# A change to a kernel

A Trainium2 kernel in raw Bass. Each change is traced through the code before it is run; then its result is given, and at the end why.

## The inputs

From the reference program:

~~~python
kernel_name = 'mk_prb_d1_jaxref_r4_421ae0'
_drawn_inputs = setup_inputs
def setup_inputs(seed: int=0):
    np.random.seed(seed)
    _w = jnp.asarray
    def _L0_attn_setup():
        import jax, jax.numpy as jnp
        import numpy as np
        D_MODEL = 256
        N_HEADS = 16
        HEAD_DIM = D_MODEL // N_HEADS
        BUCKET = 64
        key = jax.random.key(seed)
        k1, k2, k3 = jax.random.split(key, 3)
        B, T = (4, 1024)
        x = jax.random.normal(k1, (B, T, D_MODEL), dtype=jnp.float32)
        W_qkv = jax.random.normal(k2, (3 * D_MODEL, D_MODEL), dtype=jnp.float32) * D_MODEL ** (-0.5)
        W_out = jax.random.normal(k3, (D_MODEL, D_MODEL), dtype=jnp.float32) * D_MODEL ** (-0.5)
        return {'x': x, 'W_qkv': W_qkv, 'W_out': W_out}
    _L0_attn_in = _L0_attn_setup()
    def _L0_ffn_setup():
        import jax, jax.numpy as jnp
        import numpy as np
        BLOCK = 16
        _GRID = jnp.array([0.0, 0.5, 1.0, 1.5, 2.0, 3.0, 4.0, 6.0], dtype=jnp.float32)
        _MID = jnp.array([0.25, 0.75, 1.25, 1.75, 2.5, 3.5, 5.0], dtype=jnp.float32)
        def fp4_quant_dequant(x):
            shape = x.shape
            xb = x.reshape(shape[:-1] + (shape[-1] // BLOCK, BLOCK))
            scale = jnp.max(jnp.abs(xb), axis=-1, keepdims=True) / 6.0
            scale = jnp.maximum(scale, jnp.float32(1e-12))
            xn = xb / scale
            idx = jnp.searchsorted(_MID, jnp.abs(xn))
            q = _GRID[idx] * jnp.sign(xn) * scale
            return q.reshape(shape)
        def fp4_linear(x, w):
            xq = fp4_quant_dequant(x)
            wq = fp4_quant_dequant(w)
            return jnp.einsum('bsk,nk->bsn', xq, wq)
        key = jax.random.key(seed)
        k1, k2, k3, k4 = jax.random.split(key, 4)
        H, I = (256, 704)
        x = jax.random.normal(k1, (4, 1024, H), dtype=jnp.float32)
        w_gate = jax.random.normal(k2, (I, H), dtype=jnp.float32) * 0.02
        w_up = jax.random.normal(k3, (I, H), dtype=jnp.float32) * 0.02
        w_down = jax.random.normal(k4, (H, I), dtype=jnp.float32) * 0.02
        return {'x': x, 'w_gate': w_gate, 'w_up': w_up, 'w_down': w_down}
    _L0_ffn_in = _L0_ffn_setup()
    _d = {'L0_attn_x': _L0_attn_in['x'], 'L0_attn_W_qkv': _L0_attn_in['W_qkv'], 'L0_attn_W_out': _L0_attn_in['W_out'], 'L0_ffn_w_gate': _L0_ffn_in['w_gate'], 'L0_ffn_w_up': _L0_ffn_in['w_up'], 'L0_ffn_w_down': _L0_ffn_in['w_down']}
    _x0 = _d['L0_attn_x']
    _d['L0_attn_x'] = jax.random.normal(jax.random.fold_in(jax.random.key(seed), 1), (8, 2048, 256), dtype=_x0.dtype)
    del _x0
    return _d
def setup_inputs(seed=0):
    import zlib
    import numpy as np
    out = dict(_drawn_inputs(seed))
    spreads = {}
    factors = {}
    for name, (base, spread) in spreads.items():
        noise = np.random.default_rng([zlib.crc32(name.encode()), seed]).standard_normal(out[name].shape)
        drawn = base * np.exp(spread * noise) if base else spread * noise
        out[name] = jnp.asarray(drawn.astype(out[name].dtype))
    for name, factor in factors.items():
        out[name] = (out[name] * factor).astype(out[name].dtype)
    return out
~~~

## The kernel

This version passes the check below. Parts that the changes do not touch are left out, as marked.

~~~python
import concourse.bass as bass
from concourse import mybir
from contextlib import ExitStack
def linear_attention_fp4_ffn_block(nc, x, wqkv_t, wout_t, wgate, wup, wdown, out):
    fp32, fp16, bf16, i32, u16 = mybir.dt.float32, mybir.dt.float16, mybir.dt.bfloat16, mybir.dt.int32, mybir.dt.uint16
    ALU = mybir.AluOpType
    ACT = mybir.ActivationFunctionType
    AX = mybir.AxisListType
    ABSMAX = bass.bass_isa.ReduceOp.absmax
    P = 128
    NTOK, D = x.shape
    NT = NTOK // P
    NP = NT // 2
    HEADS, HD = 16, 16
    BUCKET = 64
    SEQ = 2048
    SEQ_TILES = SEQ // BUCKET
    KC = D // P
    HG = 2
    HH = HEADS // (2 * HG)
    VW = HH * HD
    CW = VW + HH
    SW = CW + HH
    F = wgate.shape[0]
    FH = F // 2
    BL = 16
    XB, FB = D // BL, F // BL
    HT = 2 * F // P
    FC = F // P
    FR = F - FC * P
    WR = 8
    WP = F // WR
    XS = 2.0 ** 11
    EPS = 1e-5
    SIX = 1.0 / 6.0
    TINY = 1e-12
    MSQ = float((0.185 * 2.0 ** 22) ** 0.5)
    MROUND = 563.0 * 8192.0 + 4096.0
    SIX_TIE = SIX * (1.0 + 2.5 * 2.0 ** -23)
    TIE = 1.0 - 2.0 ** -22
# ... lines 41 to 47 stand in the diff
        def sb(name, shape, dt=fp32):
            return ctx.enter_context(nc.sbuf_tensor(name, shape, dt))
        def pb(name):
            return ctx.enter_context(nc.psum_tensor(name, [P, 512], fp32))
        def sem(name):
            return ctx.enter_context(nc.semaphore(name))
        raw_qkv = sb("raw_qkv", [P, KC, 3 * D])
        raw_out = sb("raw_out", [P, KC, D])
        raw_gate = sb("raw_gate", [WP, WR, D])
        raw_up = sb("raw_up", [WP, WR, D])
        raw_down = sb("raw_down", [P, KC, F])
        w_qkv = sb("w_qkv", [P, 2, KC, 3 * D], fp16)
        w_out = sb("w_out", [P, 2, KC, D], fp16)
        w_gate = sb("w_gate", [P, 2, KC, F], fp16)
        w_up = sb("w_up", [P, 2, KC, F], fp16)
        w_down_cat = sb("w_down_cat", [P, HT, D], fp16)
# ... lines 64 to 69 left out
        q_cols = sb("q_cols", [P, KC, 3 * F], fp16)
# ... lines 71 to 82 left out
        ident16 = sb("ident16", [P, P], fp16)
# ... lines 84 to 89 left out
        xring = sb("xring", [P, XCH, 2, D])
# ... lines 91 to 118 left out
        xq_s = sb("xq_s", [P, 2, 2, D], fp16)
        xqt = sb("xqt", [P, 2, 2, D], fp16)
# ... lines 121 to 132 left out
        hq_s = q_flat[:, 0:4 * F].rearrange("p (t k) -> p t k", t=2)
        hqt = q_flat[:, 4 * F:4 * F + 2 * HT * P].rearrange("p (t m k) -> p t m k", t=2, k=P)
# ... lines 135 to 142 left out
        tr16 = trp[:, 0:2 * P].bitcast(fp16)
# ... lines 144 to 168 left out
        q_max = sem("q_max")
        q_shift = sem("q_shift")
        q_exp = sem("q_exp")
        kv_done = sem("kv_done")
        qt_tr = sem("qt_tr")
        qt_done = sem("qt_done")
        ctx_done = sem("ctx_done")
        snap_done = sem("snap_done")
        num_done = sem("num_done")
        att_step = sem("att_step")
        att_tr = sem("att_tr")
        att_split = sem("att_split")
# ... lines 181 to 194 stand in the diff
        o_step = sem("o_step")
        x_dram = x.rearrange("(q s n t p) d -> q n s p t d", s=2, t=2, p=BUCKET, n=SEQ_TILES // 2)
        out_dram = out.rearrange("(q s n t p) d -> q n s p t d", s=2, t=2, p=BUCKET, n=SEQ_TILES // 2)
        def after(t, per=1, nth=None):
            nth = per if nth is None else nth
            if isinstance(t, int):
                return 0 if t < 0 else NT * per if t >= NT else t * per + nth
            return t * per + nth
        def begun(t):
            return not isinstance(t, int) or t >= 0
        def is_tile(t):
            return not isinstance(t, int) or 0 <= t < NT
        def pairs_of(ap):
            return ap.rearrange("p (o b i) -> p o b i", o=1, i=1).broadcast_to([P, BL // 2, ap.shape[1], 2])
        def twice(ap):
            return ap.rearrange("p (b i) -> p b i", i=1).broadcast_to([P, ap.shape[1], 2])
        def over_pairs(ap):
            return ap.rearrange("p (o c) -> p o c", o=1).broadcast_to([P, BL // 2, ap.shape[1]])
        block = ctx.enter_context(nc.Block())
        @block.sync
        def _(sp):
            step_rows = WP // (BL // 2)
            for done, dst, src in ((w_in[0], raw_gate, wgate), (w_in[1], raw_up, wup)):
                rows = src.rearrange("(o i p b) k -> o p b i k", i=2, p=step_rows, b=WR // 2)
                for o in range(BL // 2):
                    sp.dma_start(dst[o * step_rows:(o + 1) * step_rows, :, :].rearrange("p (b i) k -> p b i k", i=2),
                                 rows[o]).then_inc(done, 16)
            for done, dst, src in ((w_in[2], raw_down, wdown.rearrange("(c p) k -> p c k", p=P)),
                                   (w_in[3], raw_qkv, wqkv_t.rearrange("(c p) n -> p c n", p=P)),
                                   (w_in[4], raw_out, wout_t.rearrange("(c p) n -> p c n", p=P))):
                sp.dma_start(dst[:, :, :], src).then_inc(done, 16)
            SP_N = SEQ_TILES // 2
            halves = [slice(s * BUCKET, (s + 1) * BUCKET) for s in range(2)]
            def load(q, n):
# ... lines 229 to 261 stand in the diff
            nc.gpsimd.memset(ident32[:, :], 0.0).then_inc(pool_zero, 1)
            nc.gpsimd.memset(mask[:, :, :], 1.0).then_inc(pool_zero, 1)
            nc.gpsimd.memset(neg_half[:, :], -0.5).then_inc(pool_zero, 1)
            nc.gpsimd.memset(zeros16[:, :], 0.0).then_inc(pool_zero, 1)
            nc.gpsimd.memset(vaug[:, :, :, :, :, :], 0.0).then_inc(pool_zero, 1)
            nc.gpsimd.memset(var_mul[:, :], 1.0 / D * XS ** -2).then_inc(pool_zero, 1)
            nc.gpsimd.memset(var_add[:, :], EPS * XS ** -2).then_inc(pool_zero, 1)
            pool.wait_ge(pool_zero, 7)
            nc.gpsimd.affine_select(out=ident32[:, :], in_=ident32[:, :], compare_op=ALU.not_equal, fill=1.0,
                                    base=0, pattern=[[-1, P]], channel_multiplier=1).then_inc(pool_zero, 1)
            for i, (cols, pat) in enumerate(((mask[:, :, 0:VW].rearrange("p f (h e) -> p f h e", e=HD), [[-VW, 2], [-HD, HH], [0, HD]]),
                                             (mask[:, :, VW:CW], [[-VW, 2], [-HD, HH]]))):
                nc.gpsimd.affine_select(out=cols, in_=cols, compare_op=ALU.is_ge, fill=0.0, base=0,
                                        pattern=pat, channel_multiplier=1).then_inc(pool_zero, 1)
                pool.wait_ge(pool_zero, 9 + 2 * i)
                nc.gpsimd.affine_select(out=cols, in_=cols, compare_op=ALU.is_ge, fill=0.0, base=HD - 1,
                                        pattern=[[-step, n] for step, n in pat], channel_multiplier=-1).then_inc(pool_zero, 1)
            pool.wait_ge(pool_zero, 12)
            nc.gpsimd.tensor_copy(ident16[:, :], ident32[:, :]).then_inc(consts, 1)
# ... lines 281 to 284 left out
            nc.gpsimd.tensor_tensor(minus16[:, :], zeros16[:, 0:P], ident16[:, :], ALU.subtract).then_inc(minus_ready, 1)
# ... lines 286 to 290 left out
            def rstd_of(t, par):
# ... lines 292 to 294 left out
                if begun(t - 2):
# ... lines 296 to 308 left out
            def step(n, d):
                k, par, odd = 2 * n + d, d, 1 - d
# ... lines 311 to 313 left out
            for n, (w, dst) in enumerate(((raw_qkv, w_qkv), (raw_out, w_out))):
# ... lines 315 to 328 left out
            with pool.Fori(2, NP - 2) as n:
                for d in range(2):
                    step(n, d)
            for n in range(NP - 2, NP + 2):
# ... lines 333 to 335 left out
        def _(act):
# ... lines 337 to 339 left out
            def high_rows(m):
                act.wait_ge(mat_step[m], 9)
                nc.scalar.activation(q_rows[0:WP, m, 0, :].rearrange("p (x b i) -> p x b i", i=2, b=XB),
                                     mat_mid[m][:, :].rearrange("p (x i b) -> p x b i", i=2, b=XB), ACT.Copy).then_inc(mat_hi[m], 1)
            def copy_rows(m):
                for part in range(2):
                    for c in range(KC):
# ... lines 347 to 349 left out
                        nc.scalar.activation((w_gate, w_up)[m][:, part, c, :].rearrange("k (p r) -> k r p", r=WR),
                                             src.rearrange("k (r p) -> k r p", r=WR), ACT.Copy).then_inc(prep_ev, 1)
            def mean_waits(n, d):
# ... lines 353 to 356 left out
                if begun(t - 1):
                    act.wait_ge(squares_done, after(t - 1))
                if begun(t - 2):
                    act.wait_ge(rstd_step, after(t - 2, 4))
            def mean_of(n, d):
# ... lines 362 to 364 left out
                nc.scalar.activation(scratch[:, :], xring[:, (n + d // 2) % XCH, d % 2, :], ACT.Copy, scale=-1.0 / D,
# ... lines 366 to 370 left out
            def squares_of(n, d):
# ... lines 372 to 374 left out
                nc.scalar.activation(scratch[:, :], xring[:, (n + d // 2) % XCH, d % 2, :], ACT.Square,
                                     bias=neg_mean[:, d % 2, :], accum_out=squares[:, d % 2, :])\
                    .then_inc(squares_done, 1)
            def normalise_waits(t):
# ... lines 379 to 381 left out
                if begun(t - 2):
                    act.wait_ge(xnt_tr, after(t - 2))
                if begun(t - 2):
                    act.wait_ge(xq_step, after(t - 2, 8, 6))
            def normalise(n, d):
                if not is_tile(2 * n + d):
                    return
                nc.scalar.activation(xn[:, d % 2, :], xring[:, (n + d // 2) % XCH, d % 2, :], ACT.Identity,
                                     bias=shift[:, d % 2, :], scale=rstd[:, d % 2, :]).then_inc(xn_done, 1)
            def split_xnt(t, par, part):
                if not is_tile(t):
                    return
                act.wait_ge((xnt_tr, xnt_less)[part], after(t))
                if part == 0 and begun(t - 2):
                    act.wait_ge(qkv_done, after(t - 2))
                nc.scalar.activation(xnt[:, par, part, :], tr32, ACT.Copy).then_inc(xnt_split, 1)
            def exp_k(t, par):
# ... lines 399 to 404 left out
                for s in range(2):
                    rows = slice(s * BUCKET, (s + 1) * BUCKET)
                    nc.scalar.activation(vaug[rows, par, :, :, s, 0:VW].rearrange("p g f e -> p (g f) e"),
                                         kv[rows, D:2 * D].rearrange("p (o e) -> p o e", e=VW), ACT.Copy,
                                         scale=2.0 ** -19).then_inc(kv_done, 1)
            def exp_q(t, par):
# ... lines 411 to 413 left out
                if begun(t - 2):
                    act.wait_ge(qt_tr, after(t - 2))
                nc.scalar.activation(qexp[:, par, :], qsh[:, par, :], ACT.Exp, scale=c_q[:, :]).then_inc(q_exp, 1)
            def copy_qt(t, par):
                if not is_tile(t):
                    return
                act.wait_ge(qt_tr, after(t))
                if begun(t - 2):
                    act.wait_ge(num_done, after(t - 2))
                nc.scalar.activation(qt[:, par, :], tr32, ACT.Copy).then_inc(qt_done, 1)
            def split_att(t, par, part):
                if not is_tile(t):
                    return
                act.wait_ge((att_tr, att_less)[part], after(t))
# ... lines 428 to 441 stand in the diff
                act.wait_ge(gu_done, after(t, 2, half + 1))
                if begun(t - 1):
# ... lines 444 to 478 stand in the diff
            step(-2, 0)
            step(-2, 1)
            for n, (w, dst) in enumerate(((raw_qkv, w_qkv), (raw_out, w_out))):
                act.wait_ge(factors, 8)
                nc.scalar.activation(dst[:, 0, :, :], w[:, :, :], ACT.Copy, scale=wscale[:, n:n + 1]).then_inc(proj_hi, 1)
                nc.scalar.activation(w[:, :, :], w[:, :, :], ACT.Copy, scale=wscale[:, n:n + 1]).then_inc(proj_hi, 1)
            step(-1, 0)
            high_rows(0)
            magic_w(2)
            copy_rows(0)
            high_rows(1)
# ... lines 490 to 492 left out
            for i, (dst, parts) in enumerate(((w_down_cat[:, 0:4, :], P), (w_down_cat[:, 4:8, :], P),
# ... lines 494 to 497 left out
                nc.scalar.activation(dst, src.rearrange("k (m n) -> k m n", n=D), ACT.Copy).then_inc(prep_ev, 1)
# ... lines 499 to 501 left out
            with act.Fori(2, NP - 2) as n:
                for d in range(2):
                    step(n, d)
            for n in range(NP - 2, NP + 2):
# ... lines 506 to 508 left out
        def _(dve):
# ... lines 510 to 559 left out
            def shift_q(t, par):
# ... lines 561 to 563 left out
                if begun(t - 2):
# ... lines 565 to 569 left out
            def snapshot(t):
# ... lines 571 to 573 left out
                if begun(t - 1):
# ... lines 575 to 579 left out
            def attention(t, par, part):
# ... lines 581 to 583 left out
                if part == 0:
                    dve.wait_ge(num_done, after(t))
                    if begun(t - 1):
# ... lines 587 to 595 left out
                if part == 3:
                    dve.wait_ge(att_step, after(t, 4, 3))
                    if begun(t - 2):
# ... lines 599 to 603 left out
            def gate_h(t, half, par):
# ... lines 605 to 607 left out
                if begun(t - 1):
# ... lines 609 to 612 left out
            def times_up(t, half, par):
# ... lines 614 to 616 left out
                if begun(t - 2):
                    dve.wait_ge(hq_step, after(t - 2, 14, 8))
                nc.vector.tensor_tensor(h[:, par, half * FH:(half + 1) * FH], ga[:, half, :],
                                        unit[(par + half) % 2][1][:, 0:FH], ALU.mult).then_inc(h_done, 1)
            def block_max_h(t, par):
# ... lines 622 to 624 left out
                nc.vector.tensor_reduce(hblk[:, 0, :], h[:, par, :].rearrange("p (o b i) -> p b o i", b=FB, i=2), AX.XY, ALU.max,
                                        apply_absolute_value=True).then_inc(hq_step, 1)
            def block_max_x(t, par):
# ... lines 628 to 630 left out
                nc.vector.tensor_reduce(xblk[:, 0, :], xn[:, par, :].rearrange("p (b j) -> p b j", j=BL), AX.X, ALU.max,
                                        apply_absolute_value=True).then_inc(xq_step, 1)
            def block_scales(t, par, u, upar):
                do_h, do_x = is_tile(t), is_tile(u)
                if do_x:
                    dve.wait_ge(xq_step, after(u, 8, 1))
                    nc.vector.tensor_scalar(xblk[:, 1, :], xblk[:, 0, :], SIX_TIE * 2.0 ** 11, XS * TINY * 2.0 ** 11, ALU.mult, ALU.max)\
                        .then_inc(xq_step, 1)
                if do_h:
                    dve.wait_ge(hq_step, after(t, 14, 1))
                    nc.vector.tensor_scalar(hblk[:, 1, :], hblk[:, 0, :], SIX_TIE, h_floor[:, :], ALU.mult, ALU.max)\
                        .then_inc(hq_step, 1)
                if do_x:
                    dve.wait_ge(xq_step, after(u, 8, 2))
                    nc.vector.reciprocal(xblk[:, 2, :], xblk[:, 1, :]).then_inc(xq_step, 1)
                if do_h:
                    dve.wait_ge(hq_step, after(t, 14, 2))
                    nc.vector.tensor_reduce(hrow[:, 0, :], hblk[:, 1, :], AX.X, ALU.max).then_inc(hq_step, 1)
                if do_h:
                    nc.vector.reciprocal(hblk[:, 2, :], hblk[:, 1, :]).then_inc(hq_step, 1)
                    dve.wait_ge(hq_step, after(t, 14, 3))
                    nc.vector.tensor_scalar(hrow[:, 1, :], hrow[:, 0, :], 2.0 ** -23, None, ALU.mult)\
                        .then_inc(hq_step, 1)
                if do_x:
                    nc.vector.tensor_copy(xs_hi[:, :].rearrange("p (b i) -> p b i", i=2), twice(xblk[:, 1, :])).then_inc(xq_step, 1)
                if do_h:
                    dve.wait_ge(hq_step, after(t, 14, 5))
                    nc.vector.reciprocal(hrow[:, 2, :], hrow[:, 1, :]).then_inc(hq_step, 1)
                if do_x:
                    dve.wait_ge(xq_step, after(u, 8, 4))
                    nc.vector.tensor_tensor(xs_lo[:, :].rearrange("p (b i) -> p b i", i=2), twice(xblk[:, 1, :]),
                                            xs_hi[:, :].rearrange("p (b i) -> p b i", i=2), ALU.subtract).then_inc(xq_step, 1)
                if do_h:
                    dve.wait_ge(hq_step, after(t, 14, 6))
                    nc.vector.tensor_scalar(hs_hi[:, :].rearrange("p (b i) -> p b i", i=2), twice(hblk[:, 1, :]), hrow[:, 2, :], None, ALU.mult)\
                        .then_inc(hq_step, 1)
            def over_scales_h(t, par):
                if not is_tile(t):
                    return
                dve.wait_ge(hq_step, after(t, 14, 4))
                if begun(t - 1):
                    dve.wait_ge(hq_step, after(t - 1, 14, 9))
                rows = lambda ap: ap.rearrange("p (o b i) -> p o b i", b=FB, i=2)
                nc.vector.tensor_tensor(rows(hv[:, :]), rows(h[:, par, :]), pairs_of(hblk[:, 2, :]), ALU.mult)\
                    .then_inc(hq_step, 1)
            def over_scales_x(t, par):
                if not is_tile(t):
                    return
                dve.wait_ge(xq_step, after(t, 8, 3))
                if begun(t - 1):
                    dve.wait_ge(xq_round, after(t - 1, 3, 1))
                nc.vector.tensor_tensor(xv[:, :].rearrange("p (o b i) -> p o b i", b=XB, i=2),
                                        xn[:, par, :].rearrange("p (b o i) -> p o b i", b=XB, i=2),
                                        pairs_of(xblk[:, 2, :]), ALU.mult).then_inc(xq_step, 1)
            def round_h(t, part):
                if not is_tile(t):
                    return
                if part == 0:
                    dve.wait_ge(hq_step, after(t, 14, 8))
                    nc.vector.tensor_scalar(hw[:, :], hv[:, :].bitcast(u16)[:, 1:2 * F:2], 1, None, ALU.bitwise_or)\
                        .then_inc(hq_step, 1)
                if part == 1:
                    dve.wait_ge(hq_step, after(t, 14, 9))
                    nc.vector.tensor_scalar(hu[:, :], hw[:, :].bitcast(bf16), 2.0 ** -14, None, ALU.mult)\
                        .then_inc(hq_step, 1)
                if part == 2:
                    dve.wait_ge(hq_step, after(t, 14, 10))
                    if begun(t - 1):
                        dve.wait_ge(hq_step, after(t - 1, 14))
                    nc.vector.tensor_scalar(hq[:, :], hu[:, :].bitcast(u16), GRID16, -GRID16, ALU.add, ALU.add)\
                        .then_inc(hq_step, 1)
            def round_x(t, part):
                if not is_tile(t):
                    return
                if part == 0:
                    dve.wait_ge(xq_step, after(t, 8, 6))
# ... lines 707 to 709 left out
                    dve.wait_ge(xq_round, after(t, 3, 1))
                    nc.vector.tensor_scalar(xu[:, :], xw[:, :].bitcast(bf16), 2.0 ** -3, None, ALU.mult)\
                        .then_inc(xq_round, 1)
                if part == 2:
                    dve.wait_ge(xq_round, after(t, 3, 2))
                    if begun(t - 1):
                        dve.wait_ge(xq_step, after(t - 1, 8))
                    nc.vector.tensor_scalar(xq[:, :], xu[:, :].bitcast(u16), GRID16, -GRID16, ALU.add, ALU.add)\
                        .then_inc(xq_round, 1)
            def scale_h(t, par, part):
                if not is_tile(t):
                    return
# ... lines 722 to 728 stand in the diff
                if not is_tile(t):
                    return
                rows = lambda ap: ap.rearrange("p (o c) -> p o c", c=2 * XB)
# ... lines 732 to 738 stand in the diff
                    .then_inc(xq_step, 1)
            def row_factor(t, par):
                if not is_tile(t):
                    return
                dve.wait_ge(hq_step, after(t, 14, 7))
                nc.vector.scalar_tensor_tensor(hs_lo[:, :].rearrange("p (b i) -> p b i", i=2), twice(hblk[:, 1, :]), hrow[:, 2, :],
                                               hs_hi[:, :].rearrange("p (b i) -> p b i", i=2), ALU.mult,
                                               ALU.subtract).then_inc(hq_step, 1)
                if begun(t - 2):
                    dve.wait_ge(o_step, after(t - 2, 2))
                nc.vector.tensor_scalar(c_row[:, par, :], hrow[:, 1, :], c_d[:, :], None, ALU.mult)\
                    .then_inc(c_row_done, 1)
            def add_up(n, d, part):
                t = 2 * n + d
                if not is_tile(t):
                    return
                here = xring[:, (n + d // 2) % XCH, d % 2, :]
                if part == 0:
                    dve.wait_ge(proj_done, after(t))
                    if begun(t - 2):
                        dve.wait_ge(o_step, after(t - 2, 2))
                    nc.vector.scalar_tensor_tensor(osum[:, d % 2, :], attp, c_o[:, :], here, ALU.mult, ALU.add)\
                        .then_inc(o_step, 1)
                else:
                    dve.wait_ge(o_step, after(t, 2, 1))
                    dve.wait_ge(c_row_done, after(t))
                    nc.vector.scalar_tensor_tensor(here, downp, c_row[:, d % 2, :], osum[:, d % 2, :], ALU.mult,
                                                   ALU.add).then_inc(o_step, 1)
            def step(n, d):
                k, par, odd = 2 * n + d, d, 1 - d
                block_max_x(k + 2, par)
                scale_x(k + 1, odd)
                block_max_h(k - 1, odd)
                block_scales(k - 1, odd, k + 2, par)
                max_q(k + 1, odd)
                over_scales_h(k - 1, odd)
                shift_q(k + 1, odd)
                add_up(n, d - 3, 0)
                round_h(k - 1, 0)
                over_scales_x(k + 2, par)
                round_h(k - 1, 1)
                add_up(n, d - 3, 1)
                round_h(k - 1, 2)
                gate_h(k, 0, par)
                row_factor(k - 1, odd)
                round_x(k + 2, 0)
                times_up(k, 0, par)
                round_x(k + 2, 1)
                attention(k, par, 0)
                scale_h(k - 1, odd, 0)
                scale_h(k - 1, odd, 1)
# ... lines 790 to 847 left out
            down = [mat_mid[2][:, c * F:(c + 1) * F].rearrange("p (o i b) -> p o b i", i=2, b=FB) for c in range(KC)]
            cols = lambda c, i: q_cols[:, c, i * F:(i + 1) * F].rearrange("p (o b i) -> p o b i", i=2, b=FB)
            for i in range(2):
                for c in range(KC):
                    nc.vector.tensor_copy(cols(c, i), down[c]).then_inc(mat_hi[2], 1)
            dve.wait_ge(mat_hi[2], KC)
            for c in range(KC):
# ... lines 855 to 859 left out
            with dve.Fori(2, NP - 2) as n:
                for d in range(2):
                    step(n, d)
            for n in range(NP - 2, NP + 2):
# ... lines 864 to 866 left out
        def _(pe):
            pe.wait_ge(consts, 7)
            pe.wait_ge(minus_ready, 1)
            def clear_context():
                nc.tensor.matmul(ctxp[:, 0:2 * HG * CW], zeros16[:, 0:P], zeros16[:, :], start=True, stop=True,
                                 skip_group_check=True).then_inc(ctx_done, 1)
            def three_passes(outs, stat_hi, stat_lo, hi, lo, first, last):
                for o, m in zip(outs, hi):
                    nc.tensor.matmul(o, stat_hi, m, start=first, stop=False)
                for o, m in zip(outs, lo):
                    nc.tensor.matmul(o, stat_hi, m, start=False, stop=False)
                for o, m in zip(outs, hi):
                    end = nc.tensor.matmul(o, stat_lo, m, start=False, stop=last)
                return end
            def transpose_xn(t, par):
# ... lines 882 to 893 stand in the diff
                last.then_inc(xnt_tr, 1)
            def less_xn(t, par):
                if not is_tile(t):
                    return
                pe.wait_ge(xnt_split, after(t, 2, 1))
                nc.tensor.matmul(tr32, minus16[:, :], xnt[:, par, 0, :], start=False, stop=True, skip_group_check=True)\
                    .then_inc(xnt_less, 1)
            def project_qkv(t, par):
                if not is_tile(t):
                    return
                pe.wait_ge(xnt_split, after(t, 2))
                if begun(t - 2):
                    pe.wait_ge(h_done, after(t - 2, 2, 1))
                outs = (unit[par][0][:, :], unit[par][1][:, 0:D])
                for c in range(KC):
                    hi, lo = ((w_qkv[:, s, c, D:3 * D], w_qkv[:, s, c, 0:D]) for s in range(2))
                    last = three_passes(outs, xnt[:, par, 0, c * P:(c + 1) * P], xnt[:, par, 1, c * P:(c + 1) * P],
                                        hi, lo, c == 0, c == KC - 1)
                last.then_inc(qkv_done, 1)
            def transpose_q(t, par):
                if not is_tile(t):
# ... lines 915 to 922 stand in the diff
                last.then_inc(qt_tr, 1)
            def bucket(t, par, clears):
                if not is_tile(t):
                    return
                pe.wait_ge(snap_done, after(t))
                pe.wait_ge(qt_done, after(t))
                if begun(t - 1):
                    pe.wait_ge(att_step, after(t - 1, 4))
                for g in range(HG):
                    for s in range(2):
                        rows = slice(s * BUCKET, (s + 1) * BUCKET)
                        last = nc.tensor.matmul(nump[rows, g * 2 * SW:(g + 1) * 2 * SW],
                                                qt[:, par, g * P + s * BUCKET:g * P + (s + 1) * BUCKET],
                                                snap[:, g, s, :, :].rearrange("p f c -> p (f c)"), start=True, stop=True)
                last.then_inc(num_done, 1)
                if clears:
                    clear_context()
                    return
                pe.wait_ge(kv_done, after(t, 3))
                for g in range(HG):
                    for f in range(2):
                        last = nc.tensor.matmul(ctxp[f * VW:(f + 1) * VW, g * 2 * CW:(g + 1) * 2 * CW],
                                                kexp[:, par, g * P + f * VW:g * P + (f + 1) * VW],
                                                vaug[:, par, g, f, :, :].rearrange("p s c -> p (s c)"),
                                                start=False, stop=False, skip_group_check=True)
                last.then_inc(ctx_done, 1)
            def transpose_att(t, par):
# ... lines 950 to 958 stand in the diff
                last.then_inc(att_tr, 1)
            def less_att(t, par):
                if not is_tile(t):
                    return
# ... lines 963 to 982 stand in the diff
                elif 0 in chunks:
                    pe.wait_ge(q_shift, after(t + 1))
                    pe.wait_ge(kv_done, after(t + 1, 3))
                cols = slice(half * FH, (half + 1) * FH)
                for c in chunks:
                    hi, lo = ((w_gate[:, s, c, cols], w_up[:, s, c, cols]) for s in range(2))
                    last = three_passes((gate[:, 0:FH], up[:, 0:FH]), xqt[:, par, 0, c * P:(c + 1) * P],
# ... lines 990 to 1011 stand in the diff
                pe.wait_ge(att_split, after(t, 2))
                if begun(t - 1):
                    pe.wait_ge(o_step, after(t - 1, 2))
                for c in range(KC):
                    three_passes((attp,), att_t[:, par, 0, c * P:(c + 1) * P], att_t[:, par, 1, c * P:(c + 1) * P],
                                 (w_out[:, 0, c, :],), (w_out[:, 1, c, :],), c == 0, c == KC - 1)
# ... lines 1018 to 1024 stand in the diff
                        nc.tensor.matmul(downp, hqt[:, par, m, :], w_down_lo[:, m, :], start=False, stop=False)
                nc.tensor.matmul(downp, hqt[0:FR, par, FC, :], w_down_lo[0:FR, FC, :], start=False, stop=True)\
# ... lines 1027 to 1048 stand in the diff
            step(-2, 1)
            step(-1, 0)
            for n in range(2):
                if n == 1:
                    pe.wait_ge(proj_lo, 1)
                    step(-1, 1)
                for part in range(2):
                    pe.wait_ge((mat_hi, mat_lo)[part][n], 1)
                    for c in range(KC):
                        i = n * 4 + part * 2 + c
                        if i > 3:
                            pe.wait_ge(prep_ev, i - 3)
                        bank = prep_banks[i % 4][:, :].bitcast(fp16)
                        for r in range(WR):
                            last = nc.tensor.transpose(bank[:, r * WP:(r + 1) * WP],
                                                       q_rows[0:WP, n, part, r * D + c * P:r * D + (c + 1) * P],
                                                       ident16[0:WP, 0:WP])
                        last.then_inc(prep_tr, 1)
            pe.wait_ge(mat_hi[2], 2 * KC)
            lo0 = 2 * F
            for i, starts in enumerate(([m * P for m in range(0, 4)], [m * P for m in range(4, 8)],
                                        [m * P for m in range(8, 11)], [lo0 + m * P for m in range(0, 4)],
                                        [lo0 + 4 * P], [lo0 + 5 * P])):
                if i == 3:
                    pe.wait_ge(mat_lo[2], KC)
# ... lines 1074 to 1076 left out
                for m, at in enumerate(starts):
                    for c in range(KC):
                        last = nc.tensor.transpose(bank[0:width, m * D + c * P:m * D + (c + 1) * P],
                                                   q_cols[:, c, at:at + width], ident16[:, :])
                last.then_inc(prep_tr, 1)
            pe.wait_ge(proj_lo, 2)
            pe.wait_ge(prep_ev, 14)
            seq_pairs = SEQ_TILES // 2
# ... lines 1085 to 1087 left out
            with pe.Fori(2, seq_pairs - 1) as n:
                for d in range(2):
                    step(n, d)
            with pe.Fori(1, NT // SEQ_TILES) as s:
                for d in range(2):
                    step(s * seq_pairs - 1, d, ends=(d == 1))
                with pe.Fori(0, seq_pairs - 1) as m:
                    for d in range(2):
                        step(s * seq_pairs + m, d)
            for n in range(NP - 1, NP + 1):
                for d in range(2):
                    step(n, d)
def kernel(L0_attn_x, L0_attn_W_qkv, L0_attn_W_out, L0_ffn_w_gate, L0_ffn_w_up, L0_ffn_w_down):
# ... lines 1101 to 1103 left out
    B, T, D = L0_attn_x.shape
# ... lines 1105 to 1125 left out
~~~

## The check

Each version is built for the chip and then run in the instruction-level simulator with its race detector on. The run must end, and the outputs must be finite and agree with the reference within bounds. A version can fail by a data race, a semaphore race, a deadlock, NaN or inf, wrong values, a read of memory that it has not written, or a refusal by the build. The simulator fills memory that was never written with NaN and refuses most reads of bytes that still belong to an earlier tile.

## Change 1, to the kernel above

~~~diff
--- before.py
+++ after.py
@@ -41,7 +41,8 @@
     UNTIE = 1.0 - 2.5 * 2.0 ** -23
     GRID16 = 1.5 * 2.0 ** 32
     XCH = 8
-    STORE_LAG = 4
+    STORE_LAG = 3
+    LOAD_LEAD = 4
     MATRICES = (("gate", WP, WR * D), ("up", WP, WR * D), ("down", P, KC * F))
     ctx = ExitStack()
     with ctx:
@@ -181,14 +182,13 @@
         att_less = sem("att_less")
         xq_step = sem("xq_step")
         xq_round = sem("xq_round")
-        xq_tr = sem("xq_tr")
         xqt_done = sem("xqt_done")
         gu_done = sem("gu_done")
         tanh_done = sem("tanh_done")
         ga_done = sem("ga_done")
         h_done = sem("h_done")
         hq_step = sem("hq_step")
-        hq_tr = sem("hq_tr")
+        sp_turn = sem("sp_turn")
         hqt_done = sem("hqt_done")
         c_row_done = sem("c_row_done")
         proj_done = sem("proj_done")
@@ -229,33 +229,74 @@
                 i = q * SP_N + n
                 if not isinstance(i, int) or i >= 1:
                     sp.wait_ge(x_in, i * 32)
+                sp.sem_inc(sp_turn, 1)
                 if not isinstance(i, int) or i >= XCH:
                     sp.wait_ge(x_out, (i - XCH + 1) * 32)
+                sp.sem_inc(sp_turn, 1)
                 for s in range(2):
                     sp.dma_start(xring[halves[s], n % XCH, :, :], x_dram[q, n, s]).then_inc(x_in, 16)
             def store(q, n):
                 i = q * SP_N + n
                 if not isinstance(i, int) or i >= 1:
                     sp.wait_ge(x_out, i * 32)
+                sp.sem_inc(sp_turn, 1)
                 sp.wait_ge(o_step, (i + 1) * 4)
+                sp.sem_inc(sp_turn, 1)
                 for s in range(2):
                     sp.dma_start(out_dram[q, n, s], xring[halves[s], n % XCH, :, :]).then_inc(x_out, 16)
-            for n in range(XCH):
+            def turn_xq(t, par):
+                if not is_tile(t):
+                    return
+                sp.wait_ge(xq_step, after(t, 8))
+                sp.sem_inc(sp_turn, 1)
+                if begun(t - 2):
+                    sp.wait_ge(gu_done, after(t - 2, 2))
+                sp.sem_inc(sp_turn, 1)
+                sp.dma_start_transpose(xqt[:, par, :, :].rearrange("p s (c k) -> p (s c) k", k=P),
+                                       xq_s[:, par, :, :].rearrange("p s k -> p (s k)")).then_inc(xqt_done, 16)
+            def turn_h(t, par):
+                if not is_tile(t):
+                    return
+                sp.wait_ge(hq_step, after(t, 14))
+                sp.sem_inc(sp_turn, 1)
+                if begun(t - 2):
+                    sp.wait_ge(proj_done, after(t - 2))
+                sp.sem_inc(sp_turn, 1)
+                sp.dma_start_transpose(hqt[:, par, :, :], hq_s[:, par, :]).then_inc(hqt_done, 16)
+            def turn(i):
+                for d in range(2):
+                    turn_xq(2 * i + d + 1, 1 - d)
+                    turn_h(2 * i + d - 1, 1 - d)
+            def pair(q, n, loads=True, stores=True):
+                turn(q * SP_N + n)
+                if loads:
+                    load(*((q, n + LOAD_LEAD) if not isinstance(n, int) or n + LOAD_LEAD < SP_N else (q + 1, n + LOAD_LEAD - SP_N)))
+                if stores:
+                    store(*((q, n - STORE_LAG) if not isinstance(n, int) or n >= STORE_LAG else (q - 1, n - STORE_LAG + SP_N)))
+            last = NT // SEQ_TILES - 1
+            for n in range(LOAD_LEAD):
                 load(0, n)
-                if n >= STORE_LAG:
-                    store(0, n - STORE_LAG)
-            with sp.Fori(XCH, SP_N) as n:
-                load(0, n)
-                store(0, n - STORE_LAG)
-            with sp.Fori(1, NT // SEQ_TILES) as q:
+            turn(-1)
+            for n in range(STORE_LAG):
+                pair(0, n, stores=False)
+            for n in range(STORE_LAG, 2 * LOAD_LEAD):
+                pair(0, n)
+            with sp.Fori(2 * LOAD_LEAD, SP_N - LOAD_LEAD) as n:
+                pair(0, n)
+            with sp.Fori(1, last) as q:
+                for n in range(SP_N - LOAD_LEAD, SP_N):
+                    pair(q - 1, n)
                 for n in range(STORE_LAG):
-                    load(q, n)
-                    store(q - 1, SP_N - STORE_LAG + n)
-                with sp.Fori(STORE_LAG, SP_N) as n:
-                    load(q, n)
-                    store(q, n - STORE_LAG)
+                    pair(q, n)
+                with sp.Fori(STORE_LAG, SP_N - LOAD_LEAD) as n:
+                    pair(q, n)
+            for n in range(SP_N - LOAD_LEAD, SP_N):
+                pair(last - 1, n)
+            for n in range(SP_N):
+                pair(last, n, loads=(n < SP_N - LOAD_LEAD))
+            turn(NP)
             for n in range(SP_N - STORE_LAG, SP_N):
-                store(NT // SEQ_TILES - 1, n)
+                store(last, n)
             sp.wait_ge(x_out, NP * 32)
         @block.gpsimd
         def _(pool):
@@ -428,14 +469,6 @@
                 if part == 0 and begun(t - 2):
                     act.wait_ge(proj_done, after(t - 2))
                 nc.scalar.activation(att_t[:, par, part, :], tr32, ACT.Copy).then_inc(att_split, 1)
-            def copy_xqt(t, par):
-                if not is_tile(t):
-                    return
-                act.wait_ge(xq_tr, after(t))
-                if begun(t - 2):
-                    act.wait_ge(gu_done, after(t - 2, 2))
-                nc.scalar.activation(xqt[:, par, :, :], tr16.rearrange("p (s k) -> p s k", s=2), ACT.Copy)\
-                    .then_inc(xqt_done, 1)
             def tanh_gate(t, half, par):
                 if not is_tile(t):
                     return
@@ -444,35 +477,22 @@
                     act.wait_ge(ga_done, after(t - 1, 2, half + 1))
                 nc.scalar.activation(th[:, half, :], unit[(par + half) % 2][0][:, 0:FH], ACT.Tanh, scale=c_g[:, :])\
                     .then_inc(tanh_done, 1)
-            def copy_hqt(t, par, fill):
-                if not is_tile(t):
-                    return
-                m0, m1 = 4 * fill, min(4 * fill + 4, HT)
-                act.wait_ge(hq_tr, after(t, 3, fill + 1))
-                if begun(t - 2):
-                    act.wait_ge(proj_done, after(t - 2))
-                nc.scalar.activation(hqt[:, par, m0:m1, :], tr16[:, 0:(m1 - m0) * P]
-                                     .rearrange("p (m k) -> p m k", k=P), ACT.Copy).then_inc(hqt_done, 1)
             def step(n, d):
                 k, par, odd = 2 * n + d, d, 1 - d
-                copy_hqt(k - 2, par, 0)
                 split_att(k - 1, odd, 0)
                 exp_k(k + 1, odd)
                 split_att(k - 1, odd, 1)
-                copy_hqt(k - 2, par, 1)
-                copy_hqt(k - 2, par, 2)
                 exp_q(k + 1, odd)
                 tanh_gate(k, 0, par)
                 split_xnt(k + 2, par, 0)
                 normalise_waits(k + 3)
                 mean_waits(n, d + 4)
+                split_xnt(k + 2, par, 1)
                 tanh_gate(k, 1, par)
-                split_xnt(k + 2, par, 1)
-                copy_qt(k + 1, odd)
                 normalise(n, d + 3)
                 mean_of(n, d + 4)
                 squares_wait(k + 4)
-                copy_xqt(k + 1, odd)
+                copy_qt(k + 1, odd)
                 squares_of(n, d + 4)
             magic_w(0)
             magic_w(1)
@@ -722,7 +742,7 @@
                 rows = lambda ap: ap.rearrange("p (o c) -> p o c", c=2 * FB)
                 dve.wait_ge(hq_step, after(t, 14, 12))
                 if begun(t - 2):
-                    dve.wait_ge(hq_tr, after(t - 2, 3))
+                    dve.wait_ge(hqt_done, after(t - 2) * 16)
                 nc.vector.tensor_tensor(rows(hq_s[:, par, part * F:(part + 1) * F]), rows(hq[:, :].bitcast(fp16)),
                                         over_pairs((hs_hi, hs_lo)[part][:, :]), ALU.mult).then_inc(hq_step, 1)
             def scale_x(t, par):
@@ -732,7 +752,7 @@
                 dve.wait_ge(xq_round, after(t, 3))
                 dve.wait_ge(xq_step, after(t, 8, 5))
                 if begun(t - 2):
-                    dve.wait_ge(xq_tr, after(t - 2))
+                    dve.wait_ge(xqt_done, after(t - 2) * 16)
                 nc.vector.tensor_tensor(rows(xq_s[:, par, 0, :]), rows(xq[:, :].bitcast(fp16)), over_pairs(xs_hi[:, :]), ALU.mult)\
                     .then_inc(xq_step, 1)
                 nc.vector.tensor_tensor(rows(xq_s[:, par, 1, :]), rows(xq[:, :].bitcast(fp16)), over_pairs(xs_lo[:, :]), ALU.mult)\
@@ -882,12 +902,12 @@
                 if not is_tile(t):
                     return
                 pe.wait_ge(xn_done, after(t))
-                if begun(t - 4):
-                    pe.wait_ge(hqt_done, after(t - 4, 3))
+                if begun(t - 3):
+                    pe.wait_ge(att_split, after(t - 3, 2))
+                elif begun(t - 2):
+                    pe.wait_ge(qt_done, after(t - 2))
                 elif t > 0:
                     pe.wait_ge(xnt_split, after(t - 1, 2))
-                    pe.wait_ge(xqt_done, after(t - 2))
-                    pe.wait_ge(att_split, after(t - 3, 2))
                 for c in range(KC):
                     last = nc.tensor.matmul(tr32[:, c * P:(c + 1) * P], xn[:, par, c * P:(c + 1) * P], ident32[:, :],
                                             start=(c == 0), stop=False, is_transpose=True, skip_group_check=True)
@@ -915,8 +935,8 @@
                     return
                 pe.wait_ge(q_exp, after(t))
                 pe.wait_ge(xnt_split, after(t + 1, 2))
-                if begun(t - 3):
-                    pe.wait_ge(hqt_done, after(t - 3, 3))
+                if begun(t - 2):
+                    pe.wait_ge(att_split, after(t - 2, 2))
                 for c in range(KC):
                     last = nc.tensor.transpose(tr32[:, c * P:(c + 1) * P], qexp[:, par, c * P:(c + 1) * P],
                                                ident32[:, :])
@@ -950,9 +970,7 @@
                 if not is_tile(t):
                     return
                 pe.wait_ge(att_step, after(t, 4))
-                if begun(t - 1):
-                    pe.wait_ge(hqt_done, after(t - 1, 3, 1))
-                pe.wait_ge(xqt_done, after(t + 1))
+                pe.wait_ge(qt_done, after(t + 1))
                 for c in range(KC):
                     last = nc.tensor.matmul(tr32[:, c * P:(c + 1) * P], att[:, par, c * P:(c + 1) * P], ident32[:, :],
                                             start=(c == 0), stop=False, is_transpose=True, skip_group_check=True)
@@ -963,20 +981,11 @@
                 pe.wait_ge(att_split, after(t, 2, 1))
                 nc.tensor.matmul(tr32, minus16[:, :], att_t[:, par, 0, :], start=False, stop=True, skip_group_check=True)\
                     .then_inc(att_less, 1)
-            def transpose_xq(t, par):
-                if not is_tile(t):
-                    return
-                pe.wait_ge(xq_step, after(t, 8))
-                pe.wait_ge(qt_done, after(t))
-                for i in range(2 * KC):
-                    last = nc.tensor.transpose(tr16[:, i * P:(i + 1) * P],
-                                               xq_s[:, par, i // KC, (i % KC) * P:(i % KC + 1) * P], ident16[:, :])
-                last.then_inc(xq_tr, 1)
             def gate_up(t, half, par, chunks=range(KC)):
                 if not is_tile(t):
                     return
                 gate, up = unit[(par + half) % 2]
-                pe.wait_ge(xqt_done, after(t))
+                pe.wait_ge(xqt_done, after(t) * 16)
                 if half == 0:
                     if begun(t - 1) and 0 in chunks:
                         pe.wait_ge(h_done, after(t - 1, 2))
@@ -990,22 +999,6 @@
                                         xqt[:, par, 1, c * P:(c + 1) * P], hi, lo, c == 0, c == KC - 1)
                 if KC - 1 in chunks:
                     last.then_inc(gu_done, 1)
-            def transpose_h(t, par, fill):
-                if not is_tile(t):
-                    return
-                pe.wait_ge(hq_step, after(t, 14))
-                if fill == 0:
-                    pe.wait_ge(xqt_done, after(t + 2))
-                    if begun(t - 1):
-                        pe.wait_ge(hqt_done, after(t - 1, 3))
-                else:
-                    pe.wait_ge(hqt_done, after(t, 3, fill))
-                if fill == 1:
-                    pe.wait_ge(att_split, after(t + 1, 2))
-                for i, m in enumerate(range(4 * fill, min(4 * fill + 4, HT))):
-                    last = nc.tensor.transpose(tr16[:, i * P:(i + 1) * P], hq_s[:, par, m * P:(m + 1) * P],
-                                               ident16[:, :])
-                last.then_inc(hq_tr, 1)
             def project_att(t, par):
                 if not is_tile(t):
                     return
@@ -1018,7 +1011,7 @@
             def project_h(t, par):
                 if not is_tile(t):
                     return
-                pe.wait_ge(hqt_done, after(t, 3))
+                pe.wait_ge(hqt_done, after(t) * 16)
                 for m in range(HT):
                     nc.tensor.matmul(downp, hqt[:, par, m, :], w_down_cat[:, m, :], start=(m == 0), stop=False)
                     if m < FC:
@@ -1027,22 +1020,17 @@
                     .then_inc(proj_done, 1)
             def step(n, d, ends=False):
                 k, par, odd = 2 * n + d, d, 1 - d
-                transpose_h(k - 2, par, 0)
                 project_qkv(k + 1, odd)
                 transpose_att(k - 1, odd)
                 bucket(k, par, ends)
                 less_att(k - 1, odd)
-                gate_up(k, 0, par, (0,))
-                transpose_h(k - 2, par, 1)
-                gate_up(k, 0, par, (1,))
-                transpose_h(k - 2, par, 2)
+                gate_up(k, 0, par)
+                transpose_xn(k + 2, par)
                 gate_up(k, 1, par, (0,))
-                transpose_xn(k + 2, par)
+                less_xn(k + 2, par)
                 gate_up(k, 1, par, (1,))
-                less_xn(k + 2, par)
                 transpose_q(k + 1, odd)
                 project_att(k - 2, par)
-                transpose_xq(k + 1, odd)
                 project_h(k - 2, par)
             clear_context()
             step(-2, 0)
~~~

### Trace

1. The hunks, in order.
- Constants: `STORE_LAG` goes 4 to 3, and `LOAD_LEAD = 4` is new.
- Semaphores: `xq_tr` and `hq_tr` go, `sp_turn` comes.
- SP: `turn_xq` and `turn_h` transpose `xq_s` to `xqt` and `hq_s` to `hqt` by DMA, adding 16 to `xqt_done` and `hqt_done`. The load/store schedule is rebuilt.
- ACT: `copy_xqt` and `copy_hqt` go; `split_xnt(...,1)` and `copy_qt` move.
- DVE: `scale_h` and `scale_x` wait on `hqt_done` and `xqt_done`, times 16.
- PE: new waits guard `tr32`; `transpose_xq` and `transpose_h` go; `gate_up` and `project_h` wait on counts times 16; the step is reordered.

2. Are the transposes legal? fp16, 128 partitions, SBUF destination, issued from SP. The Trainium skill's DMA page asks for HWDGE, 2-byte data, a partition count that is a multiple of 16, and 32-byte alignment. For `hqt`, the offset inside `q_flat` is 4·704·2 = 5632 bytes = 176·32, and one parity is 11·128·2 = 2816 = 88·32. The bases are in lines left out. Shapes: `xq_s` gives 512 columns to 4 blocks of 128, and `hq_s` gives 1408 to 11. Block s·2+c of `xqt` holds columns s·256+c·128, which is what `gate_up` slices. Only SP transposes, so there is one stream.

3. SP coverage, with NT = 128, NP = 64, SP_N = 16, last = 3. Loads 0..3 come first. `turn(-1)` turns only xq(0). Pair 0 turns xq(1), xq(2), h(0) and loads pair 4. Pairs 0–2, 3–7, then `Fori(8, 12)`. The q loop (1, 2) takes 12..15 of q-1, then 0..2, then 3..11; next come 12..15 of q=2 and all of q=3. Pair 63 turns xq(127), h(125), h(126), and `turn(NP)` turns h(127). Final stores are 13..15. Every tile is turned once, and every pair is loaded and stored once.

4. Can SP block itself? Pair n loads i = n+4 and waits for `x_out` of pair n-4, whose store was issued in pair n-1. The store of n-3 needs o_step for tile 2n-5, from `add_up` in DVE step 2n-2. `turn_h(2n)` needs `scale_h(2n)` in DVE step 2n+1, which needs `gate_up(2n+1)`, hence xq(2n+1), issued earlier in the same `turn`. ACT step 2n+1 takes the mean of tile 2n+5 in pair n+2, loaded by pair n-2. The chain always reaches back.

5. The `tr32` bank. PE step k: `transpose_att(k-1)`, `less_att(k-1)`, `transpose_xn(k+2)`, `less_xn(k+2)`, `transpose_q(k+1)`.
- `transpose_att(k-1)` waits `qt_done` of k, the previous occupant.
- `transpose_xn(t=k+2)` waits `att_split` of t-3 = k-1.
- `transpose_q(t=k+1)` waits `xnt_split` of k+2.
First trips: t=1 waits `xnt_split` of 0; t=2 takes the `elif begun(t - 2)` arm and waits `qt_done` of 0, since q(0) was transposed in step -1. At k=NT, `after(NT)` clamps to 128. Each occupant's ACT copies are finished before the next write.

6. ACT against PE for a cycle. `split_xnt(k+2,1)` now precedes `tanh_gate(k,1)`. It needs `less_xn`, behind `gate_up(k,1,(0,))`, which waits `q_shift` and `kv_done` of k+1. `exp_k(k+1)` is earlier on ACT, and `shift_q(k+1)` is early in DVE step k. `transpose_q(k+1)` needs `exp_q(k+1)`, earlier on ACT. `copy_qt` follows `transpose_q`. No cycle shows.

7. Reuse of buffers. `turn_xq(t)` waits `gu_done` of t-2 in full before overwriting `xqt[par]`; `turn_h(t)` waits `proj_done` of t-2. `scale_x(t)` waits `xqt_done` of t-2 before rewriting `xq_s[par]`, and `scale_h` likewise. Data reuse two tiles apart is closed, provided those counts mean what they say.

8. Do they? `xqt_done` and `hqt_done` are each fed by consecutive DMAs. The DMA page says up to 16 engines finish independently, and that when two DMAs in flight share one semaphore, a wait for the first can pass before its data landed. Can DMAs t-1 and t be in flight together? `load` prevents this for itself with `sp.wait_ge(x_in, i * 32)`, and `store` with `x_out, i * 32`. `turn_xq` has only `xq_step` of t and `gu_done` of t-2, and no wait on `xqt_done`.

9. Does some chain imply `xqt_done` of t-1? `xq_step` of t comes from `scale_x(t)` near the start of DVE step k = t-1, after `block_max_x(t+1)`. `scale_x(t)` itself waits only for `xqt_done` of t-2. DVE step k-1 contains `gate_h(k-1)`, so it implies `gate_up(k-1)`, that is xqt of t-2. `xn(k+2)`, read by `block_max_x`, is written in ACT step k-1, behind `tanh_gate(k-1,1)`: again t-2. The consumer of xqt(t-1) is `gate_up(k)` in PE step k, and DVE meets its result only in `gate_h(k)`, after `scale_x(k+1)`.

10. Does the SP queue between them close it? Between xq(2i+1) and xq(2i+2) stands `turn_h(2i-1)`, which waits `hq_step` of 2i-1, from DVE step 2i: `gate_h(2i)` implies xqt of 2i, not of 2i+1. Load and store waits concern `x_in`, `x_out` and old `o_step`. Issue order on SP is not completion order. With i = 2: DMAs 5 and 6 can overlap, and `gate_up(5)` waits `xqt_done >= 96`. With 80 from tiles 0..4, a mix of increments from DMAs 5 and 6 can make up the 16.

11. The same for `hqt_done`: `turn_h(t)` needs `hq_step` of t, from DVE step t+1. `add_up` there concerns tile t-2, `scale_h(t)` waits for t-2, and `proj_done` is for t-2. The consumer of h(t-1), `project_h(t-1)`, ends PE step t+1 and is not awaited. `project_h(t-1)` waiting `t*16` can therefore be met partly by DMA t.

12. `sp_turn` is only incremented and never waited on, so it orders nothing extra. It rises to under 800, below counts already used (`x_in` reaches 2048).

13. Weighing. The schedule, bank handover and buffer reuse hold. The unclosed fault is that consecutive transposes share `xqt_done` (and `hqt_done`) without the previous count being awaited, while the kernel's own loads and stores wait for exactly that. Timing may keep the values right, yet the wait can be met by different increments, so a semaphore race report is the likely first failure. What could make it pass is a detector that treats transposes of one queue as ordered.

Verdict before the run: it fails with a semaphore race (chance of passing: 30 in 100).

### Result

The version failed with a data race.

~~~text
RaceCondition: Single-core race (core 0)
READ(xq_s) without proper synchronization with prior op WRITE(xq_s) which is DVE instruction #52, but this READ is only synchronized with DVE instructions through #51. The current op is SDMA packets on HWDGE queue of SP (qSPDynamicHW) engines 0,1,2,3,4,5,6,7,8,9,10,11,12,13,14,15 (#27 on engine 0).
Prior Instruction I-2680 : DVE TensorTensor out=[dt.float16@xq_s_set+256:[[1024, 128], [1, 256]]] in=[dt.float16@xq_set:[[256, 128], [1, 256]], dt.float16@xs_lo_set:[[32, 128], [0, 8], [1, 32]]] op=AluOpType.mult  update:S[xq_step]++1
Current Instruction I-93 :  SP DmaTransposeAnt out=[dt.float16@xqt_set:[[1024, 128], [128, 4], [1, 128]]] in=[dt.float16@xq_s_set:[[1024, 128], [1, 512]]] tile_src_rows=16 tile_src_cols=128  update:S[xqt_done]+=16
~~~

## Trying a fix

The transpose I-93 reads `xq_s`, but its wait covers DVE only through #51; #52 writes the low half, columns 256 on. In DVE `step`, `block_max_x(k + 2, par)` precedes `scale_x(k + 1, odd)`. For tile 0, `xq_step` thus reads 6 after `over_scales_x`, 7 after tile 1's block maximum, then 8 and 9 from `scale_x`. `after(t, 8)` is met by the high half alone. The removed `transpose_xq` also waited for `qt_done`, which follows `shift_q`, later on DVE; `turn_xq` lost that. The wait must be 8t+9, but 1024 for the last tile: `after(t + 1, 8, 1)` clamps so. `hq_step` does not interleave tiles, so 14 is exact. Separately, the shared counts of steps 8 to 11 get a wait for the previous transpose in both functions.

~~~diff
--- before.py
+++ after.py
@@ -248,5 +248,8 @@
                 if not is_tile(t):
                     return
-                sp.wait_ge(xq_step, after(t, 8))
+                if begun(t - 1):
+                    sp.wait_ge(xqt_done, after(t - 1) * 16)
+                sp.sem_inc(sp_turn, 1)
+                sp.wait_ge(xq_step, after(t + 1, 8, 1))
                 sp.sem_inc(sp_turn, 1)
                 if begun(t - 2):
@@ -258,4 +261,7 @@
                 if not is_tile(t):
                     return
+                if begun(t - 1):
+                    sp.wait_ge(hqt_done, after(t - 1) * 16)
+                sp.sem_inc(sp_turn, 1)
                 sp.wait_ge(hq_step, after(t, 14))
                 sp.sem_inc(sp_turn, 1)
~~~

The count 8t+9 includes both `scale_x` writes, and tile 127 waits for 1024, which is reached. It adds no new dependency, since the block maximum already precedes `scale_x` on DVE. The completion waits concern DMAs issued earlier on SP, so they cannot block it forever, and they order each increment after the counted ones. `sp_turn` stays near 1024. What remains is a hidden ordering fault in left-out lines or in the transposes' layout. Chance of passing: 72 in 100.

The patched version passed the check.

The run confirms that the patched version passes as a whole, not on a chip. It cures the early read; the waits on `xqt_done` and `hqt_done`, not tested alone, give up overlap of consecutive transposes of a kind. "The wait must be 8t+9" holds only for this issue order: issuing `scale_x` before `block_max_x` would keep `after(t, 8)`. That `qt_done` follows `shift_q` rests partly on left-out lines of `exp_q` and `shift_q`. "It adds no new dependency" is true of the next tile's block maximum only: the wait now also covers the second `scale_x` write, which is the cure.

## Why change 1 failed

A count orders a reader only after the increments that reach it first in the producer's issue order; this is arithmetic on the code's own lines. Before the change, from k = 0 on, `gate_up` waited for `q_shift` ahead of `transpose_xq(k + 1)` on PE; `shift_q`, whose left-out lines should raise it, follows both writes on DVE. On a chip nothing orders this read either. The DMA page puts semaphore waits on the issuing sequencer, so stale low halves are possible; not run.

The trace in hindsight. Step 9 came closest and stopped short. It wrote that "`xq_step` of t comes from `scale_x(t)` near the start of DVE step k = t-1, after `block_max_x(t+1)`" and so held the deciding order, but did not ask whether the count 8(t+1) covers all of `scale_x(t)`. Counting 6 + 1 + 1 = 8 from the printed `step` and `block_scales` would have shown it. Step 7 closed reuse of `xq_s` from the writer's side only, with "provided those counts mean what they say"; step 8 then checked only `xqt_done` and `hqt_done`. No step listed the PE waits lost with `transpose_xq`. Step 13 therefore named the shared counts as the unclosed fault and a semaphore race as the likely first report, while the run reported the early read of `xq_s`.

The sharing in steps 8 to 11 is a fair second hazard by what step 8 cites, but the run that failed reports only the early read. The patched version closes it by waiting on SP for the previous transpose of the same kind; since both mends ran together, no run shows whether the check would have reported it.

To carry over. When a read moves to another queue, recount the semaphore it waits on in the producer's real issue order, including increments made early for the next tile, and list the earlier waits on the old queue that may have hidden a short count.
